# A change to a kernel

A Trainium2 kernel in raw Bass. Each change is traced through the code before it is run; then its result is given, and at the end why.

## The inputs

From the reference program:

~~~python
kernel_name = 'mk_decoder_preln_d2_seqx_r4_3b2358'
~~~

The reference program's inputs, by name, type and shape:

~~~text
x: float32 [16, 112, 512]
ctx_2048: float32 [16, 375, 512]
mask_BxSx4224_bf0: bool [16, 112, 1056]
L0_attn_weight_qkv: float32 [768, 512]
L0_attn_weight_proj: float32 [512, 512]
L0_xattn_ln_w: float32 [512]
L0_xattn_ln_b: float32 [512]
L0_xattn_wq: float32 [2048, 512]
L0_xattn_wq_scale: float32 []
L0_xattn_q_in_scale: float32 [512]
L0_xattn_wqx: float32 [2048, 512]
L0_xattn_wqx_scale: float32 []
L0_xattn_qx_in_scale: float32 [512]
L0_xattn_wk: float32 [1024, 512]
L0_xattn_wk_scale: float32 []
L0_xattn_k_in_scale: float32 [512]
L0_xattn_wv: float32 [1024, 512]
L0_xattn_wv_scale: float32 []
L0_xattn_v_in_scale: float32 [512]
L0_xattn_w_kv_x: float32 [2048, 512]
L0_xattn_qln_w: float32 [128]
L0_xattn_qln_b: float32 [128]
L0_xattn_kln_w: float32 [128]
L0_xattn_kln_b: float32 [128]
L0_xattn_qxln_w: float32 [128]
L0_xattn_qxln_b: float32 [128]
L0_xattn_kxln_w: float32 [128]
L0_xattn_kxln_b: float32 [128]
L0_xattn_wproj: float32 [512, 4096]
L0_xattn_proj_w_scale: float32 []
L0_xattn_proj_in_scale: float32 []
L0_xattn_proj_smooth: float32 [4096]
L0_ffn_gate_w: float32 [512, 8]
L0_ffn_w1: float32 [8, 512, 448]
L0_ffn_w2: float32 [8, 448, 512]
L0_ffn_w3: float32 [8, 512, 448]
L0_ffn_sw1: float32 [512, 448]
L0_ffn_sw2: float32 [448, 512]
L0_ffn_sw3: float32 [512, 448]
L0_ffn_expert_bias: float32 [8]
L1_attn_Wq: float32 [512, 512]
L1_attn_bq: float32 [512]
L1_attn_Wk: float32 [512, 512]
L1_attn_bk: float32 [512]
L1_attn_Wv: float32 [512, 512]
L1_attn_bv: float32 [512]
L1_attn_Wo: float32 [512, 512]
L1_attn_bo: float32 [512]
L1_xattn_wq: float32 [512, 512]
L1_xattn_wk: float32 [512, 512]
L1_xattn_wv: float32 [512, 512]
L1_xattn_wo: float32 [512, 512]
L1_ffn_W_up: float32 [2048, 512]
L1_ffn_W_gate: float32 [2048, 512]
L1_ffn_W_down: float32 [512, 2048]
~~~

## The kernel

This version passes the check below. Parts that the changes do not touch are left out, as marked.

~~~python
from contextlib import ExitStack
import concourse.bass as bass
from concourse import mybir
from concourse.alu_op_type import AluOpType as ALU
F32 = mybir.dt.float32
F32R = mybir.dt.float32r
BF16 = mybir.dt.bfloat16
U16 = mybir.dt.uint16
I32 = mybir.dt.int32
ACT = mybir.ActivationFunctionType
AX = mybir.AxisListType
P = 128
B = 16
S = 112
# ... lines 15 to 18 left out
def wait(eng, sem, value):
    if isinstance(value, int) and value <= 0:
        return
    eng.wait_ge(sem, value)
def product(pe, out, lhs, rhs, first, last):
# ... lines 24 to 28 left out
    for n, (a, b) in enumerate(pairs):
        mm = pe.matmul(out, a, b, start=first and n == 0, stop=last and n == len(pairs) - 1)
    return mm
class Core:
# ... lines 33 to 38 left out
        self.ps = [ctx.enter_context(nc.psum_tensor(f"bank{i}", [P, 512], F32)) for i in range(8)]
# ... lines 40 to 45 left out
    def sb(self, ctx, name, shape, dt):
        return ctx.enter_context(self.nc.sbuf_tensor(name, shape, dt))
# ... lines 48 to 128 left out
def small_head_attention(k, name, xt, NT, T, wq, wk, wv, wo, KC, head_of, v_at, mask,
                         bias_q=None, bias_k=None, bias_v=None, bias_o=None, store=None, ahead=None):
    nc, ps = k.nc, k.ps
    VN = wv[0].shape[2]
    scale = 32.0 ** -0.5
    names = ("z_ready", "zT_in_psum", "z_high", "z_low", "q_in_psum", "k_in_psum", "q_taken", "k_taken",
             "qT_in_psum", "kT_in_psum", "q_ready", "k_ready", "v_in_psum",
             "v_ready", "scores_in_psum", "scores_masked", "max_ready", "max_taken_off", "probs_ready", "sums_ready",
             "inverse_ready", "probsT_in_psum", "probsT_ready", "out_in_psum", "out_ready", "outT_in_psum",
             "out_high", "out_low", "y_in_psum", "y_biased", "x_done", "x_stored", "cleared",
             "next_stat", "next_centre", "next_vareps", "next_rooted", "ahead_landed")
    s = {n: k.sem(f"{name}_{n}") for n in names}
    with ExitStack() as ctx:
# ... lines 142 to 148 left out
        prob = k.sb(ctx, f"{name}_prob", [T, 4, 4, T], F32)
        probT = k.sb(ctx, f"{name}_probT", [T, 4, 4, T], F32)
# ... lines 151 to 169 left out
        def _(pe):
# ... lines 171 to 209 left out
            def step(t, one_more, two_more):
                first = isinstance(t, int) and t == 0
# ... lines 212 to 221 left out
                if not first:
# ... lines 223 to 227 left out
                if not first:
# ... lines 229 to 231 left out
                for r in range(4):
                    pe.wait_ge(s["probs_ready"], 4 * t + r + 1)
                    if r >= 2:
                        pe.wait_ge(s["probsT_ready"], 4 * t + r - 1)
                    elif r == 1 and one_more:
                        pe.wait_ge(s["k_ready"], t + 2)
                    for c in range(4):
                        mm = pe.transpose(tiled(5 - r % 2)[0:T, c, :], prob[:, r, c, :], ident[0:T, 0:T])
                    mm.then_inc(s["probsT_in_psum"], 1)
                wait(pe, s["x_done"], t)
                for r in range(4):
                    pe.wait_ge(s["probsT_ready"], 4 * t + r + 1)
                    for c in range(4):
                        h = head_of(r, c)
                        mm = pe.matmul(ps[7][0:T, 32 * h:32 * h + 32], probT[:, r, c, :],
# ... lines 247 to 263 left out
        def _(dve):
# ... lines 265 to 278 left out
            def add_out(t):
                dve.wait_ge(s["y_in_psum"], t + 1)
                dve.tensor_tensor(xt[:, t, :], ps[7][0:T, :], xt[:, t, :], ALU.add).then_inc(s["x_done"], 1)
                if bias_o is not None:
                    dve.wait_ge(s["x_done"], t + 1)
# ... lines 284 to 293 left out
            def step(t, one_more, two_more):
                first = isinstance(t, int) and t == 0
                dve.wait_ge(s["scores_in_psum"], t + 1)
                for r in range(4):
                    dve.tensor_tensor(prob[:, r], tiled(r)[0:T], mask[:, None, :].to_broadcast([T, 4, T]),
                                      ALU.add).then_inc(s["scores_masked"], 1)
                for r in range(4):
                    dve.wait_ge(s["scores_masked"], 4 * t + r + 1)
                    dve.tensor_reduce(top[:, r], prob[:, r], AX.X, ALU.max).then_inc(s["max_ready"], 1)
                if not first:
# ... lines 304 to 306 left out
                for r in range(4):
                    dve.wait_ge(s["probs_ready"], 4 * t + r + 1)
                    dve.tensor_reduce(total[:, r], prob[:, r], AX.X, ALU.add).then_inc(s["sums_ready"], 1)
                dve.wait_ge(s["sums_ready"], 4 * t + 4)
                dve.reciprocal(inverse[:], total[:]).then_inc(s["inverse_ready"], 1)
                if not first:
# ... lines 313 to 330 left out
                if not first and ahead is not None:
# ... lines 332 to 344 left out
        def _(pool):
            def step(t, one_more, two_more):
                for r in range(4):
                    pool.wait_ge(s["max_ready"], 4 * t + r + 1)
                    pool.tensor_tensor(prob[:, r], prob[:, r], top[:, r, :, None].to_broadcast([T, 4, T]),
# ... lines 350 to 361 left out
        def _(act):
# ... lines 363 to 389 left out
            def step(t, one_more, two_more):
# ... lines 391 to 394 left out
                for r in range(4):
# ... lines 396 to 398 left out
                    act.activation(prob[:, r], prob[:, r], ACT.Exp, scale=scale).then_inc(s["probs_ready"], 1)
                if one_more:
                    evacuate_qk(t + 1)
                for r in range(4):
                    act.wait_ge(s["probsT_in_psum"], 4 * t + r + 1)
                    act.activation(probT[:, r], tiled(5 - r % 2)[0:T], ACT.Copy).then_inc(s["probsT_ready"], 1)
# ... lines 405 to 424 left out
        if store is not None:
            @block.sync
            def _(sp):
                with sp.Fori(0, NT) as t:
                    sp.wait_ge(s["x_done"], t + 1)
                    sp.dma_start(store[t], xt[:, t, :]).then_inc(s["x_stored"], 16)
                sp.wait_ge(s["x_stored"], 16 * NT)
IN_SCALE = 0
W_SCALE = 16
PROJ_SCALE = 20
LN_W, LN_B = 22, 26
HEAD_LN = 30
SMOOTH = 38
COLUMNS = 70
KEYS = 375
HALF_HEADS = 8
FP8_MAX = 448.0
NT = S * B // P
def normed_attention(k, name, x, inputs, kinds, wq, wk, wv, wo, ln_q, ln_k, smooth_inverse, head_ln, ctxT_dram=None):
    nc, ps = k.nc, k.ps
    own = ctxT_dram is None
    KT, KN = (1, S) if own else (3, KEYS // 3)
    NK = KT * KN
    H, GR = HALF_HEADS, HALF_HEADS // 2
    HS = 4 if own else 1
    NS = H // HS
    AHEAD = 2
    SLOTS = 2 if own else 3
    U = 2 + 2 * KT
    LU = 2 + KT
    UNIT_BANK = [0, 1, 4, 0] if own else [n % 2 for n in range(U)]
    NEXT_AT = {t: t - 1 for t in range(1, 1 + LU)}
    KG = [[0, 1, 2, 3]] if own else [[0], [1], [2], [3]]
    TG = 2 + len(KG)
    TBANK = [2, 3, 4] if own else [6, 7, 5, 3, 2, 4]
    Y_BANK = 5 if own else 6
    NV = len(kinds)
    NQ = min(NV, 2)
    names = ("xq_landed", "xq_ready", "xv_landed", "xv_ready", "ctx_landed", "ctx_high", "ctx_low", "unit_in_psum", "stat", "centre", "vareps",
             "rooted", "normed", "v_ready", "turned_in_psum", "turned_ready", "scores_in_psum", "minus_max", "exp_done",
             "inverse", "probs_ready", "probsT_in_psum", "probsT_ready", "cat_in_psum", "cat_scaled", "cat_clipped",
             "cat_exponent", "cat_magic", "cat_shifted", "cat_rounded", "y_in_psum", "x_done")
    s = {n: k.sem(f"{name}_{n}") for n in names}
    with ExitStack() as ctx:
        def sb(n, shape, dt=F32):
            return k.sb(ctx, f"{name}_{n}", shape, dt)
        xq = sb("xq", [P, NV, DC, S], F32R)
        if not own:
            xq_raw = sb("xq_raw", [P, DC * S], BF16)
            ctx_raw = sb("ctx_raw", [P, DC, NK])
            ctx_part = [sb(f"ctx_part{i}", [P, DC, NK], F32R) for i in range(2)]
        stats = sb("stats", [P, LU, 4, 6])
        mv = sb("mv", [P, LU, 4, 2])
        ve = sb("ve", [P, LU, 4])
        rstd = sb("rstd", [P, LU, 4])
        qn = sb("qn", [S, H, P])
        kn = sb("kn", [KN, KT, GR, P])
        v = sb("v", [KN, KT, GR * P])
        qT = sb("qT", [P, H, S])
        kT = sb("kT", [P, GR, NK])
        carry = sb("carry", [1, 1])
        neg_max = sb("neg_max", [S, H])
        total = sb("total", [S, H])
        inverse = sb("inverse", [S, H])
        prob = sb("prob", [S, SLOTS, HS, NK])
        probT_rows = sb("probT", [P, 2, KT, 4 if own else 2, S])
        probT = probT_rows[0:KN]
        scaled = sb("scaled", [P, H, S])
        clipped = probT_rows[:, 0].rearrange("p j a t -> p (j a t)").bitcast(BF16).rearrange("p (h t) -> p h t", t=S) \
            if own else sb("clipped", [P, H, S], BF16)[:]
        magic = sb("magic", [P, H, S], BF16)
        catq = sb("catq", [P, H, S], F32R)
        block = ctx.enter_context(nc.Block())
        def over_loop(eng, step):
            step(0, True)
            with eng.Fori(1, B - 1) as b:
                step(b, True)
            step(B - 1, False)
        def unit_bank(n):
            return ps[UNIT_BANK[n]]
        def unit_rows(n):
# ... lines 506 to 511 stand in the diff
            return probT[:, pair % 2, j, :, :].rearrange("p a t -> p (a t)")
        if not own:
            @block.sync
            def _(sp):
                def load(b):
                    wait(sp, s["xq_ready"], b)
                    sp.dma_start(xq_raw[:], inputs[bass.ds(b, 1)].rearrange("b p n -> p (b n)"))\
                        .then_inc(s["xq_landed"], 16)
                    wait(sp, s["ctx_low"], b)
                    sp.dma_start(ctx_raw[:], ctxT_dram[b].rearrange("p (c n) -> p c n", c=DC)).then_inc(s["ctx_landed"], 16)
                load(0)
                with sp.Fori(1, B) as b:
                    load(b)
        @block.gpsimd
        def _(pool):
            def root(b, n):
                rows = unit_rows(n)
                pool.wait_ge(s["centre"], 4 * (LU * b + n + 1))
                pool.tensor_tensor(ve[0:rows, n, :], mv[0:rows, n, :, 1], k.eps[0:rows, 0:4], ALU.add)\
                    .then_inc(s["vareps"], 1)
                pool.wait_ge(s["vareps"], LU * b + n + 1)
                pool.tensor_tensor(rstd[0:rows, n, :], ve[0:rows, n, :], k.half[0:rows, 0:4], ALU.pow)\
                    .then_inc(s["rooted"], 1)
            def round_cat(b):
                pool.wait_ge(s["cat_magic"], b + 1)
                pool.tensor_tensor(scaled[:], clipped, magic[:], ALU.add).then_inc(s["cat_shifted"], 1)
                pool.wait_ge(s["cat_shifted"], b + 1)
                pool.tensor_tensor(catq[:], scaled[:], magic[:], ALU.subtract).then_inc(s["cat_rounded"], 1)
            def step(b, one_more):
                if one_more:
                    for n in range(LU):
                        root(b + 1, n)
                round_cat(b)
            for n in range(LU):
                root(0, n)
            over_loop(pool, step)
        @block.tensor
        def _(pe):
            def unit(b, n):
                bank = unit_bank(n)[0:unit_rows(n), :]
                if n == 0:
                    pe.wait_ge(s["xq_ready"], b + 1)
                if n == 2 and not own:
                    pe.wait_ge(s["ctx_low"], b + 1)
                if n == LU and own:
                    pe.wait_ge(s["xv_ready"], b + 1)
                last = max((m for m in range(n) if UNIT_BANK[m] == UNIT_BANK[n]), default=None)
                entry = b
                if last is None:
                    last, entry = max(m for m in range(U) if UNIT_BANK[m] == UNIT_BANK[n]), b - 1
                if last >= LU:
                    wait(pe, s["v_ready"], KT * entry + last - LU + 1)
                else:
                    wait(pe, s["normed"], LU * entry + last + 1)
                for c in range(DC):
                    if n < 2:
                        lhs, rhs = [xq[:, 0, c, :]], [h[:, c, n * 512:(n + 1) * 512] for h in wq]
                    else:
                        key = n < LU
                        j = (n - 2) % KT
                        rhs = [h[:, c, 0:512] for h in (wk if key else wv)]
                        lhs = [xq[:, 1 if key else 2, c, :]] if own else \
                            [h[:, c, j * KN:(j + 1) * KN] for h in ctx_part]
                    mm = product(pe, bank, lhs, rhs, c == 0, c == DC - 1)
                mm.then_inc(s["unit_in_psum"], 1)
            def turn(b):
                for g in range(2):
                    pe.wait_ge(s["normed"], LU * b + g + 1)
                    if not own:
                        wait(pe, s["cat_scaled"], 2 * b)
                    for h in range(4):
                        mm = pe.transpose(ps[TBANK[g]][:, h * S:(h + 1) * S], qn[:, 4 * g + h, :], k.ident[0:S, 0:S])
                    mm.then_inc(s["turned_in_psum"], 1)
                pe.wait_ge(s["normed"], LU * b + LU)
                for n, groups in enumerate(KG):
                    for i, g in enumerate(groups):
                        for j in range(KT):
                            at = (i * KT + j) * KN
                            mm = pe.transpose(ps[TBANK[2 + n]][:, at:at + KN], kn[:, j, g, :], k.ident[0:KN, 0:KN])
                    mm.then_inc(s["turned_in_psum"], 1)
            def project_out(b):
                pe.wait_ge(s["cat_rounded"], b + 1)
                for h in range(H):
                    mm = product(pe, ps[Y_BANK][0:S, :], [catq[:, h, :]], [w[:, h, :] for w in wo], h == 0, h == H - 1)
                mm.then_inc(s["y_in_psum"], 1)
            def scores(b, t):
                if t == 0:
                    pe.wait_ge(s["turned_ready"], TG * b + TG)
                if t >= 3:
                    pe.wait_ge(s["exp_done"], NS * b + t - 2)
                for i in range(HS):
                    h = HS * t + i
                    mm = pe.matmul(score_bank(t)[0:S, i * NK:(i + 1) * NK], qT[:, h, :], kT[:, h // 2, :],
                                   start=True, stop=True)
# ... lines 606 to 618 stand in the diff
                if pair == 0:
                    pe.wait_ge(s["v_ready"], KT * (b + 1))
                    if own:
                        wait(pe, s["cat_scaled"], 2 * b)
                    else:
                        wait(pe, s["x_done"], b)
                pe.wait_ge(s["probsT_ready"], NS * b + (2 * pair + 1) // HS + 1)
                at = (pair % 2) * 2 * S
                for j in range(KT):
                    mm = pe.matmul(ps[6 + pair // 2][:, at:at + 2 * S], v[:, j, pair * P:(pair + 1) * P],
                                   probsT_of(pair, j), start=j == 0, stop=j == KT - 1)
                if pair % 2:
                    mm.then_inc(s["cat_in_psum"], 1)
            def step(b, one_more):
                first = isinstance(b, int) and b == 0
                if own:
                    turn(b)
                    unit(b, LU)
                    scores(b, 0)
                    scores(b, 1)
                    if one_more:
                        unit(b + 1, 0)
                        unit(b + 1, 1)
                    turn_probs(b, 0)
                    if one_more:
# ... lines 644 to 657 stand in the diff
                    if not first:
                        project_out(b - 1)
                    for t in range(NS):
                        if t + AHEAD < NS:
                            scores(b, t + AHEAD)
# ... lines 663 to 674 stand in the diff
            def cast(b):
                if not own:
                    act.wait_ge(s["xq_landed"], 16 * b + 16)
                wait(act, s["unit_in_psum"], U * (b - 1) + LU)
                source = inputs[:, 0:2, bass.ds(b, 1)].rearrange("p v b c t -> p v (b c t)") if own else xq_raw[:, None, :]
                act.activation(xq[:, 0:NQ].rearrange("p v c t -> p v (c t)"), source, ACT.Copy).then_inc(s["xq_ready"], 1)
            def cast_for_values(b):
                wait(act, s["unit_in_psum"], U * b)
                act.activation(xq[:, 2].rearrange("p c t -> p (c t)"),
                               inputs[:, 2, bass.ds(b, 1)].rearrange("p b c t -> p (b c t)"), ACT.Copy)\
                    .then_inc(s["xv_ready"], 1)
            def split_ctx(b):
                act.wait_ge(s["ctx_landed"], 16 * b + 16)
                wait(act, s["unit_in_psum"], U * b)
                act.activation(ctx_part[0][:], ctx_raw[:], ACT.Copy).then_inc(s["ctx_high"], 1)
            def take_values(b, j):
                act.wait_ge(s["unit_in_psum"], U * b + LU + j + 1)
                act.activation(v[:, j, :], unit_bank(LU + j)[0:KN, :], ACT.Copy).then_inc(s["v_ready"], 1)
            def take_turned(b):
                for n in range(TG):
                    act.wait_ge(s["turned_in_psum"], TG * b + n + 1)
                    if n < 2:
                        out = qT[:, 4 * n:4 * n + 4, :].rearrange("p h t -> p (h t)")
                        at = ln_q
                    else:
                        out = kT[:, KG[n - 2][0]:KG[n - 2][-1] + 1, :].rearrange("p g t -> p (g t)")
                        at = ln_k
                    act.activation(out, ps[TBANK[n]][:, 0:out.shape[1]], ACT.Identity, scale=head_ln[:, at:at + 1],
                                   bias=head_ln[:, at + 1:at + 2]).then_inc(s["turned_ready"], 1)
            def exponential(b, t):
                act.wait_ge(s["minus_max"], NS * b + t + 1)
                if t >= SLOTS:
                    act.wait_ge(s["probsT_in_psum"], NS * b + t - SLOTS + 1)
                for i in range(HS):
                    h = HS * t + i
                    op = act.activation(prob[:, t % SLOTS, i, :], score_bank(t)[0:S, i * NK:(i + 1) * NK], ACT.Exp,
                                        bias=neg_max[:, h:h + 1], accum_out=total[:, h:h + 1])
                op.then_inc(s["exp_done"], 1)
            def take_probsT(b, t):
# ... lines 714 to 732 stand in the diff
                    if own:
                        cast_for_values(b + 1)
                    else:
                        split_ctx(b + 1)
                for t in range(NS):
                    if t + AHEAD < NS:
                        exponential(b, t + AHEAD)
                    take_probsT(b, t)
            act.preload_act_table(ACT.Exp)
            cast(0)
            if own:
                cast_for_values(0)
            else:
                split_ctx(0)
            over_loop(act, step)
        @block.vector
        def _(dve):
            def split_ctx(b):
                dve.wait_ge(s["ctx_high"], b + 1)
                dve.tensor_tensor(ctx_part[1][:], ctx_raw[:], ctx_part[0][:].bitcast(F32), ALU.subtract)\
                    .then_inc(s["ctx_low"], 1)
            def measure(b, n):
                rows = unit_rows(n)
                dve.wait_ge(s["unit_in_psum"], U * b + n + 1)
                for h in range(4):
                    dve.bn_stats(stats[0:rows, n, h, :], unit_bank(n)[0:rows, h * P:(h + 1) * P]).then_inc(s["stat"], 1)
            def aggregate(b, n):
                rows = unit_rows(n)
                dve.wait_ge(s["stat"], 4 * (LU * b + n + 1))
                dve.tensor_copy(carry[0:1, :], k.eps[0:1, 0:1])
                for h in range(4):
                    dve.bn_aggr(mv[0:rows, n, h, :], stats[0:rows, n, h, :]).then_inc(s["centre"], 1)
            def normalise(b, n):
                rows = unit_rows(n)
                if n == 0:
                    wait(dve, s["turned_in_psum"], TG * b)
                dve.wait_ge(s["rooted"], LU * b + n + 1)
                for h in range(4):
                    out = qn[:, 4 * n + h, :] if n < 2 else kn[:, n - 2, h, :]
                    op = dve.tensor_scalar(out, unit_bank(n)[0:rows, h * P:(h + 1) * P], mv[0:rows, n, h, 0:1],
                                           rstd[0:rows, n, h:h + 1], ALU.subtract, ALU.mult)
                op.then_inc(s["normed"], 1)
            def top(b, t):
                dve.wait_ge(s["scores_in_psum"], NS * b + t + 1)
                dve.tensor_reduce(neg_max[:, HS * t:HS * (t + 1)],
                                  score_bank(t)[0:S, 0:HS * NK].rearrange("p (h n) -> p h n", h=HS), AX.X, ALU.max,
                                  negate=True).then_inc(s["minus_max"], 1)
            def invert(b, t):
                dve.wait_ge(s["exp_done"], NS * b + t + 1)
                dve.reciprocal(inverse[:, HS * t:HS * (t + 1)], total[:, HS * t:HS * (t + 1)]).then_inc(s["inverse"], 1)
            def probabilities(b, t):
                dve.wait_ge(s["inverse"], NS * b + t + 1)
                slot = prob[:, t % SLOTS]
                if own:
                    dve.tensor_tensor(slot, slot, inverse[:, HS * t:HS * (t + 1), None].to_broadcast([S, HS, NK]),
                                      ALU.mult).then_inc(s["probs_ready"], 1)
                else:
                    dve.tensor_scalar(slot[:, 0, :], slot[:, 0, :], inverse[:, t:t + 1], None, ALU.mult)\
                        .then_inc(s["probs_ready"], 1)
            def scale_cat(b, i):
                dve.wait_ge(s["cat_in_psum"], 2 * b + i + 1)
                if i == 0:
                    wait(dve, s["cat_rounded"], b)
                dve.tensor_tensor(scaled[:, 4 * i:4 * i + 4, :], ps[6 + i][:, 0:4 * S].rearrange("p (h t) -> p h t", t=S),
                                  smooth_inverse[:, 4 * i:4 * i + 4, None].to_broadcast([P, 4, S]), ALU.mult)\
                    .then_inc(s["cat_scaled"], 1)
            def round_cat(b):
                dve.wait_ge(s["cat_scaled"], 2 * b + 2)
                dve.tensor_scalar(clipped, scaled[:], FP8_MAX, -FP8_MAX, ALU.min, ALU.max).then_inc(s["cat_clipped"], 1)
                dve.wait_ge(s["cat_clipped"], b + 1)
                dve.tensor_scalar(magic[:].bitcast(U16), clipped.bitcast(U16), 0x7F80, 0x7F80,
                                  ALU.bitwise_and, ALU.bitwise_and).then_inc(s["cat_exponent"], 1)
                dve.wait_ge(s["cat_exponent"], b + 1)
                dve.tensor_scalar(magic[:], magic[:], 2.0 ** -6, 1.5 * 2.0 ** 20, ALU.max, ALU.mult)\
                    .then_inc(s["cat_magic"], 1)
            def add_out(b):
                dve.wait_ge(s["y_in_psum"], b + 1)
                dve.tensor_tensor(x[:, b, :], ps[Y_BANK][0:S, :], x[:, b, :], ALU.add).then_inc(s["x_done"], 1)
            def step(b, one_more):
                first = isinstance(b, int) and b == 0
# ... lines 813 to 816 left out
                if own:
# ... lines 818 to 829 left out
                    if not first:
# ... lines 831 to 834 left out
                else:
# ... lines 836 to 839 left out
                    if not first:
                        add_out(b - 1)
                    for t in range(NS):
                        if t + AHEAD < NS:
                            top(b, t + AHEAD)
                        if 1 <= t and t + 1 < NS:
# ... lines 846 to 857 left out
            if not own:
                split_ctx(0)
            for n in range(LU):
# ... lines 861 to 865 left out
            dve.wait_ge(s["x_done"], B)
def cross_attention_layer(k, x, io, x1, phase, xq, products_of):
    raw_scale, in_inverse, ln_cols, smooth_inverse, proj_scale, head_ln = products_of
    if True:
        for half in range(2):
            name = f"{phase}{half}"
            opening = name == "self0"
            with ExitStack() as weights:
# ... lines 874 to 884 left out
                first = (16 if phase == "cross" else 0) + HALF_HEADS * half
                for h in range(0, HALF_HEADS, 2):
                    n = first + h
# ... lines 888 to 894 left out
                normed_attention(k, name, x, xq, kinds, [h[:, :, 0:1024] for h in w],
                                 [h[:, :, 1024:1536] for h in w], [h[:, :, 1536:2048] for h in w],
                                 [h[:] for h in wo], 0 if phase == "self" else 4, 2 if phase == "self" else 6,
                                 smooth_inverse[:, first:first + HALF_HEADS], head_ln,
# ... lines 899 to 910 left out
UP_COLS = DC * HID
# ... lines 912 to 933 left out
def expert_layer(k, x, io):
    nc, ps = k.nc, k.ps
# ... lines 936 to 963 left out
    with ExitStack() as ctx:
# ... lines 965 to 991 left out
        before = sb("before", [S, S])
# ... lines 993 to 1018 left out
        def _(sp):
            def load_weights(n):
                part, j = CHUNKS[n]
                wait(sp, s["w_low"], n - RAW + 1)
                at = {"U": 0, "G": UP_COLS, "D": 2 * UP_COLS}[part]
                cols = slice(at, at + chunk_cols(n))
# ... lines 1025 to 1030 left out
            def load_rows(i):
                if is_shared(i):
                    at = shared_rows(i)
                    for b in range(at // S, (at + SLOT - 1) // S + 1):
                        sp.wait_ge(z_stored[b % 8], 16 * (b // 8 + 1))
                    src = z_dram[at:at + SLOT, :]
# ... lines 1037 to 1043 left out
            def store_rows(i):
                sp.wait_ge(s["y_ready"], i + 1)
                if is_shared(i):
                    at = shared_rows(i)
                    dst = ysh_dram[at:at + SLOT, :]
# ... lines 1049 to 1454 left out
def wide_attention_layer(k, x, io, stream, magnitudes):
    nc, ps = k.nc, k.ps
    JN, J = KEYS // 3, 3
    NK = KEYS + S
    names = ("w_high", "w_low", "z_ready", "zT_in_psum", "z_high", "z_low", "ctxT_landed", "ctx_landed", "q_in_psum",
             "k_in_psum", "q_taken", "k_taken", "qT_in_psum", "kT_in_psum", "v_in_psum", "q_ready", "k_ready", "v_ready",
             "scores_in_psum", "minus_max", "exp_done", "inverse_ready", "probsT_in_psum", "probsT_ready", "out_in_psum",
             "out_ready", "outT_in_psum", "out_high", "out_low", "y_in_psum", "x_done", "mlp_landed", "mlp_summed",
             "next_stat", "next_centre", "next_vareps", "next_rooted", "ahead_landed")
    s = {n: k.sem(f"wide_{n}") for n in names}
    with ExitStack() as ctx:
# ... lines 1466 to 1478 left out
        prob = sb("prob", [S, NK])
        probT = sb("probT", [JN, J + 1, S])
# ... lines 1481 to 1496 left out
        def _(sp):
# ... lines 1498 to 1506 left out
            for m in range(MLP_SLOTS):
                at = (1 + m) * MLP_COLS
                sp.dma_start(stream[:, at:at + MLP_COLS], io["L1f"][m]).then_inc(s["ahead_landed"], 16)
# ... lines 1510 to 1519 left out
        def _(pe):
# ... lines 1521 to 1541 left out
            def project_out(b):
                wait(pe, s["x_done"], b)
# ... lines 1544 to 1548 left out
            def step(b, one_more, two_more):
                first = isinstance(b, int) and b == 0
# ... lines 1551 to 1561 left out
                if not first:
                    transpose_out(b - 1)
                if one_more:
                    rows(b + 1, 0, wq, "q_in_psum")
                    rows(b + 1, 1, wk, "k_in_psum")
                    wait(pe, s["probsT_ready"], 2 * b)
                    turn(b + 1, 4, q, "q_taken", "qT_in_psum")
                    turn(b + 1, 0, key, "k_taken", "kT_in_psum")
                if not first:
# ... lines 1571 to 1574 left out
                for j in range(J + 1):
                    n = JN if j < J else S
                    mm = pe.transpose(tiled(4)[0:n, j, :], prob[:, j * JN:j * JN + n], k.ident[0:S, 0:S])
# ... lines 1578 to 1583 left out
                pe.wait_ge(s["probsT_ready"], 2 * b + 2)
                wait(pe, s["out_ready"], b)
                for j in range(J + 1):
                    n = JN if j < J else S
                    mm = pe.matmul(ps[5][0:S, :], probT[0:n, j, :], ctx_rows[:, j, :] if j < J else v[:],
# ... lines 1589 to 1606 left out
        def _(act):
# ... lines 1608 to 1635 left out
            def step(b, one_more, two_more):
# ... lines 1637 to 1640 left out
                act.activation(prob[:], ps[3][0:S, 0:NK], ACT.Exp, bias=neg_max[:], accum_out=total[:])\
# ... lines 1642 to 1646 left out
                act.activation(probT[:, 0:J, :], tiled(4)[0:JN, 0:J, :], ACT.Copy).then_inc(s["probsT_ready"], 1)
                act.activation(probT[0:S, J, :], tiled(4)[0:S, J, :], ACT.Copy).then_inc(s["probsT_ready"], 1)
# ... lines 1649 to 1665 left out
        def _(dve):
# ... lines 1667 to 1681 left out
            def add_out(b):
                dve.wait_ge(s["y_in_psum"], b + 1)
                dve.tensor_tensor(x[:, b, :], ps[7][0:S, :], x[:, b, :], ALU.add).then_inc(s["x_done"], 1)
            def measure_next(b):
                dve.wait_ge(s["x_done"], b + 1)
# ... lines 1687 to 1693 left out
            def step(b, one_more, two_more):
                first = isinstance(b, int) and b == 0
                dve.wait_ge(s["scores_in_psum"], b + 1)
                dve.tensor_reduce(neg_max[:], ps[3][0:S, 0:NK], AX.X, ALU.max, negate=True).then_inc(s["minus_max"], 1)
                if not first:
# ... lines 1699 to 1703 left out
                if not first:
# ... lines 1705 to 1725 left out
MLP_COLS = 3 * D
MLP_SLOTS = 4
def ternary_mlp_layer(k, x, io, stream, magnitudes):
    nc, ps = k.nc, k.ps
    GB = 4
    G = B // GB
    names = ("z_ready", "zT_in_psum", "z_high", "z_low", "up_in_psum", "gate_in_psum", "silu_ready", "h_ready",
             "h_high", "h_low", "y_in_psum", "x_done", "x_stored", "sum_ready", "total_in_psum", "mean_ready",
# ... lines 1734 to 1736 left out
    with ExitStack() as ctx:
# ... lines 1738 to 1755 left out
        def raw(m, n):
            at = (1 + m % MLP_SLOTS) * MLP_COLS + n * D
            return stream[:, at:at + D]
        @block.tensor
        def _(pe):
            def down(g, m):
                n = MC * g + m
                pe.wait_ge(s["h_low"], n + 1)
                for j in range(GB):
                    if m == 0:
                        wait(pe, s["x_done"], GB * (g - 1) + j + 1)
# ... lines 1767 to 1776 left out
            def step(g, one_more):
                for m in range(MC):
# ... lines 1779 to 1781 left out
                    for at, bank, sem, used in ((0, 0, "up_in_psum", "silu_ready"),
# ... lines 1783 to 1787 left out
                        for c in range(DC):
                            mm = product(pe, ps[bank + m % 2][:, 0:N], [signs[:, m, at + c * P:at + (c + 1) * P]],
# ... lines 1790 to 1827 left out
        def _(dve):
# ... lines 1829 to 1848 left out
            def step(g, one_more):
# ... lines 1850 to 1853 left out
                first = isinstance(g, int) and g == 0
                for m in range(MC):
# ... lines 1856 to 1858 left out
                    if first and m + 2 < MC:
# ... lines 1860 to 1870 left out
                for j in range(GB):
                    dve.scalar_tensor_tensor(out=x[:, GB * g + j, :], in0=ps[4 + j][0:S, :], scalar=neg_scale[0:S, 2:3],
                                             in1=x[:, GB * g + j, :], op0=ALU.mult, op1=ALU.add).then_inc(s["x_done"], 1)
# ... lines 1874 to 1889 left out
        def _(sp):
            for m in range(MLP_SLOTS, MC):
                sp.wait_ge(s["sign"], 3 * (m - MLP_SLOTS) + 3)
                at = (1 + m % MLP_SLOTS) * MLP_COLS
                sp.dma_start(stream[:, at:at + MLP_COLS], io["L1f"][m]).then_inc(landed[m % MLP_SLOTS], 16)
            with sp.Fori(0, B) as b:
                sp.wait_ge(s["x_done"], b + 1)
# ... lines 1897 to 1980 left out
def first_layer(k, xt, x1, xq, xq_dram, wqkv, wo, mask4, ident16, in_inverse, ln_cols, zeros):
    nc, ps = k.nc, k.ps
    T = P
    names = ("z_ready", "zT_in_psum", "z_high", "z_low", "q_in_psum", "kv_in_psum", "q_taken", "kv_taken",
             "qT_in_psum", "kT_in_psum", "q_ready", "k_ready", "scores_in_psum", "minus_max", "exp_done",
             "inverse_ready", "probsT_in_psum", "probsT_ready", "out_in_psum", "out_ready", "outT_in_psum", "out_high",
             "out_low", "y_in_psum", "x_done", "x_stored", "cleared", "stat1", "centre1", "vareps1", "rooted1", "z1_ready",
# ... lines 1988 to 1990 left out
    with ExitStack() as ctx:
# ... lines 1992 to 1999 left out
        prob = sb("prob", [T, 4, 4, T])
        probT = sb("probT", [T, 4, 4, T])
# ... lines 2002 to 2024 left out
        def _(sp):
            sp.dma_start(k.zs_dram.rearrange("(t p) d -> p t d", p=P),
                         zeros[:, None, :].to_broadcast([P, SPARSE, D])).then_inc(s["cleared"], 16)
            for t in range(NT):
                sp.wait_ge(s["x_done"], t + 1)
# ... lines 2030 to 2054 left out
        def _(pe):
            def transpose_z(t):
                pe.wait_ge(s["z_ready"], t + 1)
                wait(pe, s["probsT_ready"], 4 * (t - 2) + 3)
# ... lines 2059 to 2061 left out
            def project_qkv(t):
                pe.wait_ge(s["z_low"], t + 1)
                wait(pe, s["probsT_ready"], 4 * (t - 1))
# ... lines 2065 to 2100 left out
            def transpose_probs(t):
                for r in range(4):
                    pe.wait_ge(s["exp_done"], 4 * t + r + 1)
                    if r >= 2:
                        pe.wait_ge(s["probsT_ready"], 4 * t + r - 1)
                    elif t + 1 < NT:
                        pe.wait_ge(s["kv_taken" if r == 0 else "k_ready"], t + 2)
                    for c in range(4):
                        mm = pe.transpose(tiled(5 - r % 2)[:, c, :], prob[:, r, c, :], k.ident[:])
                    mm.then_inc(s["probsT_in_psum"], 1)
            def weigh_values(t):
                wait(pe, s["x_done"], t)
                for r in range(4):
                    pe.wait_ge(s["probsT_ready"], 4 * t + r + 1)
                    for c in range(4):
                        h = 4 * r + c
                        mm = pe.matmul(ps[7][:, 32 * h:32 * h + 32], probT[:, r, c, :],
                                       kv[:, t % 2, P + 32 * r:P + 32 * r + 32], start=True, stop=True)
                mm.then_inc(s["out_in_psum"], 1)
# ... lines 2120 to 2134 left out
            for t in range(NT):
# ... lines 2136 to 2146 left out
                weigh_values(t)
# ... lines 2148 to 2156 left out
        def _(act):
# ... lines 2158 to 2172 left out
            def exponential(t, r):
                act.wait_ge(s["minus_max"], 4 * t + r + 1)
                wait(act, s["probsT_in_psum"], 4 * (t - 1) + r + 1)
                for c in range(4):
                    op = act.activation(prob[:, r, c, :], tiled(r)[:, c, :], ACT.Exp, bias=neg_max[:, r, c:c + 1],
                                        accum_out=total[:, r, c:c + 1])
                op.then_inc(s["exp_done"], 1)
            def take_probsT(t, r):
                act.wait_ge(s["probsT_in_psum"], 4 * t + r + 1)
                act.activation(probT[:, r], tiled(5 - r % 2), ACT.Copy).then_inc(s["probsT_ready"], 1)
# ... lines 2183 to 2220 left out
        def _(dve):
# ... lines 2222 to 2238 left out
            def add_out(t):
                dve.wait_ge(s["y_in_psum"], t + 1)
                dve.tensor_tensor(xt[:, t, :], ps[7][:], xt[:, t, :], ALU.add).then_inc(s["x_done"], 1)
# ... lines 2242 to 2253 left out
            def measure_rows(t):
                dve.wait_ge(s["x_done"], t + 1)
# ... lines 2256 to 2327 left out
def decoder(nc, io):
    with ExitStack() as top:
# ... lines 2330 to 2335 left out
        with ExitStack() as cross:
# ... lines 2337 to 2340 left out
            with ExitStack() as ctx:
                xq = k.sb(ctx, "xq_self", [P, 3, B, DC, S], BF16)
                first = ctx.enter_context(ExitStack())
                w = [k.sb(first, f"a0_qkv{i}", [P, DC, 768], F32R) for i in range(2)]
                wo = [k.sb(first, f"a0_o{i}", [P, DC, D], F32R) for i in range(2)]
                mask4 = k.sb(first, "a0_mask4", [P, 4 * P], BF16)
                ident16 = k.sb(first, "a0_ident16", [P, P], BF16)
                zeros = k.sb(first, "a0_zeros", [P, D], F32)
# ... lines 2349 to 2354 left out
                first.close()
# ... lines 2356 to 2421 left out
~~~

## The check

Each version is built for the chip and then run in the instruction-level simulator with its race detector on. The run must end, and the outputs must be finite and agree with the reference within bounds. A version can fail by a data race, a semaphore race, a deadlock, NaN or inf, wrong values, a read of memory that it has not written, or a refusal by the build. The simulator fills memory that was never written with NaN and refuses most reads of bytes that still belong to an earlier tile. The race detector takes semaphore waits and drains, with what follows from them, as order. Queue order serves between TensorE's matmuls and transposes, except in the row-tile case below; on another engine it does not order a compute instruction's write after an earlier compute instruction's read, whatever the distance. It also counts as data races, when nothing orders them, two engines on one PSUM bank and 32-partition quadrant, reads included; two matmuls from different row tiles of one tiling mode into one bank and quadrant; and two Pool instructions in which different Q7 cores both read or both write the same 16 partitions, the cores being counted from each operand's start partition. A wait on an engine's compute instruction covers its earlier compute instructions. Most reads of SBUF or PSUM bytes last written under another tensor's name are refused, padding included.

## Change 1, to the kernel above

~~~diff
--- before.py
+++ after.py
@@ -506,6 +506,10 @@
             return S if n < 2 else KN
         def score_bank(t):
             return ps[2 + t % 3]
+        def probs_bank(t):
+            if own:
+                return ps[5] if t == 0 else ps[2]
+            return ps[4] if t == NS - 1 else ps[5]
         def probsT_of(pair, j):
             if own:
                 return probT[:, pair // 2, 0, 2 * (pair % 2):2 * (pair % 2) + 2, :].rearrange("p a t -> p (a t)")
@@ -606,13 +610,15 @@
                 mm.then_inc(s["scores_in_psum"], 1)
             def turn_probs(b, t):
                 pe.wait_ge(s["probs_ready"], NS * b + t + 1)
-                wait(pe, s["probsT_ready"], NS * b + t)
-                if own and t == 0:
-                    wait(pe, s["x_done"], b - 1)
+                if own:
+                    if t == 0:
+                        wait(pe, s["x_done"], b - 1)
+                else:
+                    wait(pe, s["probsT_ready"], NS * b + min(t, NS - 2))
                 for i in range(HS):
                     for j in range(KT):
                         at = (i * KT + j) * S
-                        mm = pe.transpose(ps[5][0:KN, at:at + S], prob[:, t % SLOTS, i, j * KN:(j + 1) * KN],
+                        mm = pe.transpose(probs_bank(t)[0:KN, at:at + S], prob[:, t % SLOTS, i, j * KN:(j + 1) * KN],
                                           k.ident[0:S, 0:S])
                 mm.then_inc(s["probsT_in_psum"], 1)
             def weigh_values(b, pair):
@@ -644,14 +650,16 @@
                         unit(b + 1, 2)
                     turn_probs(b, 1)
                     if not first:
-                        pe.wait_ge(s["probsT_ready"], NS * b + 2)
+                        pe.wait_ge(s["probsT_ready"], NS * b + 1)
                         project_out(b - 1)
                     for pair in range(GR):
                         weigh_values(b, pair)
                 else:
                     unit(b, LU)
+                    if not first:
+                        weigh_values(b - 1, GR - 1)
+                    unit(b, LU + 1)
                     turn(b)
-                    unit(b, LU + 1)
                     unit(b, LU + 2)
                     scores(b, 0)
                     scores(b, 1)
@@ -663,12 +671,13 @@
                         if one_more and t in NEXT_AT:
                             unit(b + 1, NEXT_AT[t])
                         turn_probs(b, t)
-                        if t >= 2 and t % 2 == 0:
-                            weigh_values(b, t // 2 - 1)
-                    weigh_values(b, GR - 1)
+                        if t >= 3 and t % 2 == 1:
+                            weigh_values(b, (t - 3) // 2)
             for n in range(LU):
                 unit(0, n)
             over_loop(pe, step)
+            if not own:
+                weigh_values(B - 1, GR - 1)
             project_out(B - 1)
         @block.scalar
         def _(act):
@@ -714,19 +723,19 @@
                 act.wait_ge(s["probsT_in_psum"], NS * b + t + 1)
                 if own:
                     wait(act, s["cat_shifted"], b)
-                    act.activation(probT[:, t, 0].rearrange("p a t -> p (a t)"), ps[5][0:KN, 0:HS * S],
+                    act.activation(probT[:, t, 0].rearrange("p a t -> p (a t)"), probs_bank(t)[0:KN, 0:HS * S],
                                    ACT.Copy).then_inc(s["probsT_ready"], 1)
                 else:
-                    act.activation(probT[:, (t // 2) % 2, :, t % 2, :], ps[5][0:KN, 0:KT * S].rearrange(
+                    act.activation(probT[:, (t // 2) % 2, :, t % 2, :], probs_bank(t)[0:KN, 0:KT * S].rearrange(
                         "p (j t) -> p j t", t=S), ACT.Copy).then_inc(s["probsT_ready"], 1)
             def step(b, one_more):
                 if one_more:
                     cast(b + 1)
                 if not own:
                     take_values(b, 0)
+                    take_values(b, 1)
                 take_turned(b)
-                for j in range(0 if own else 1, KT):
-                    take_values(b, j)
+                take_values(b, KT - 1)
                 exponential(b, 0)
                 exponential(b, 1)
                 if one_more:
~~~

### Trace

1. The diff, in order.
 - `probs_bank` is new. Self (`own`) uses ps[5] for t=0 and ps[2] for t=1. Cross uses ps[5] for t=0..6 and ps[4] for t=7.
 - `turn_probs`: self drops its `probsT_ready` wait. Cross waits for `NS*b + min(t, 6)`. The transpose writes `probs_bank(t)`.
 - PE `step`, self: the wait before `project_out` drops from 2b+2 to 2b+1.
 - PE `step`, cross: `weigh_values(b - 1, 3)` now follows `unit(b, LU)`. `unit(b, LU+1)` moves in front of `turn(b)`.
 - The cross loop weighs pairs 0, 1, 2 at t=3, 5, 7. Pair 3 goes to the next step, or after the loop for the last batch.
 - ACT: `take_probsT` reads `probs_bank(t)`. Cross takes values 0 and 1 before `take_turned`, and 2 after it.

2. Constants. Self: KT=1, HS=4, NS=2, SLOTS=2, U=4, LU=3, TBANK [2,3,4], Y_BANK 5. Cross: KT=3, KN=125, NK=375, HS=1, NS=8, SLOTS=3, U=8, LU=5, UNIT_BANK alternates 0 and 1, TBANK [6,7,5,3,2,4], Y_BANK 6. Score banks are 2, 3, 4 by t%3.

3. Self, ps[2] as the second transpose bank. Could `turn_probs(b, 1)` overwrite scores of t=0 still being read? It waits `probs_ready` 2b+2. That comes from `probabilities(b, 1)`, which waits `inverse`, itself behind `exp_done` 2b+2. That covers ACT's earlier read of ps[2] by `exponential(b, 0)`. The DVE read by `top(b, 0)` increments `minus_max`, which that exponential waited for. Closed.

4. Self, ps[2] is next written by `turn(b+1)` with g=0, which waits only `normed`. Has ACT finished reading the t=1 probabilities? `weigh_values(b, 2)` waits `probsT_ready` for 2b + 5//4 + 1 = 2b+2 on the same PE queue, before that turn. For b=0 the value is 2, for b=15 it is 32. Closed by `pe.wait_ge(s["probsT_ready"], NS * b + (2 * pair + 1) // HS + 1)`.

5. Self, ps[5]. `project_out(b-1)` writes it after waiting 2b+1, which is ACT's copy of t=0; t=1 no longer uses that bank. The following `turn_probs(b+1, 0)` waits `x_done` for b, so `add_out(b-1)` has read it. The dropped wait `NS*b+t` at t=0 was 2b, and the weighing of batch b-1 has already waited 2(b-1)+2 = 2b. At t=1 the bank differs, so nothing is lost. Transpose widths are 4*112 = 448 fp32 columns, inside one bank. Closed.

6. Cross, ps[4] at t=7. Score users of ps[4] are t=2 and t=5. `turn_probs(b, 7)` waits `probs_ready` 8b+8, behind `exp_done` 8b+8, which covers both reads. The `min` gives 8b+6. Bank 5 then still has its t=6 copy outstanding, but t=7 does not touch it. At t=6 the wait is 8b+6, as bank 5 requires; at t=0 it is 8b.
 The next ps[4] writer is `turn(b+1)`, through TBANK[5], after `weigh_values(b, 3)` has waited 8b+8. The same wait covers bank 5. Closed.

7. Cross, probT slots. Slot 0 is reused at t=4. Is pair 0 read by then? PE issues pair 0 at t=3, and ACT's copy of t=4 waits `probsT_in_psum` 8b+5, raised by the later `turn_probs(b, 4)`. Slot 1 at t=6 is behind pair 1 at t=5 likewise. In the next batch, slot 0 at t=0 is behind pair 2, and slot 1 at t=2 is behind the deferred pair 3. An increment on a PE matmul or transpose covers the PE matmuls and transposes before it.

8. Cross, ps[6] and ps[7] around the deferral. `weigh_values(b-1, 3)` gives the second `cat_in_psum` of batch b-1, value 2b. `turn(b)` comes later and waits `cat_scaled` 2b before writing ps[6], so the DVE's reads of both banks are over. Would that cycle? `unit(b, 5)` in front needs `normed` 5b+4 and `unit(b, 6)` needs 5b+5, both from DVE work for the next batch. Where `scale_cat` stands among the DVE calls is left out, in lines 846 to 857; likewise for its first half, whose pair 1 moves from t=4 to t=5. No cycle appears in the printed lines.

9. Cross, unit order. `unit(b, 7)` on bank 1 waits `v_ready` for 3b+1, raised by `take_values(b, 0)`. ACT's `take_values(b, 1)` waits `unit_in_psum` 8b+7, which PE now raises before `turn(b)`. ACT reaches `take_turned` only after that, so the two queues agree and no hang arises here.

10. The other operand of the deferred matmul is `v[:, j, pair * P:(pair + 1) * P]`. There is a single `v` of shape [KN, KT, GR*P], with no slot per batch. Who overwrites it? `act.activation(v[:, j, :], unit_bank(LU + j)[0:KN, :], ACT.Copy)`, all 512 columns, after `act.wait_ge(s["unit_in_psum"], U * b + LU + j + 1)`.
 Take b=1. PE issues `unit(1, 5)`, whose last matmul raises `unit_in_psum` to 14, then `weigh_values(0, 3)`, which reads v[:, 0, 384:512], v[:, 1, ...] and v[:, 2, ...] of batch 0. `take_values(1, 0)` waits 8+5+0+1 = 14. That increment comes from work in front of the weighing, so it says nothing about those reads.

11. Does another wait on ACT order it? ACT's order is `take_probsT(0, 7)`, which raises `probsT_ready` to 8, then `cast(2)`, waiting `xq_landed` and `unit_in_psum` 13, then `take_values(1, 0)`. The step body is printed, and none of these waits `cat_in_psum` or anything behind it. The weighing itself needs `probsT_ready` 8, from ACT's immediately preceding copy, so it runs beside ACT's next instructions. Nothing orders the PE read of v[:, 0, 384:512] with the ACT write of v[:, 0, :]. The Trainium skill's overview page says that engines run independently and synchronize only through semaphores.

12. Check of the neighbours. v[:, 1] is rewritten after `unit_in_psum` 15, raised by `unit(1, 6)` behind the weighing, so it is ordered. v[:, 2] is later still. Only the j=0 block is exposed, for b=1 through 15. The final `weigh_values(B - 1, 3)` has no later `take_values` in the same call. The old order had pair 3 in front of `unit(b, LU)`, so the same wait covered it.

13. Forecast. The self changes close. In cross attention, the deferred weighing of pair 3 reads `v` while ACT may already be replacing its first key block with the next batch's values. No semaphore connects the two, so a race detector should flag it on any schedule at b=1. Wrong values are possible from the same overlap, but the unordered pair is met first. A hang through the unseen DVE placement remains a smaller possibility.

Verdict before the run: it fails with a data race (chance of passing: 4 in 100).

### Result

The version failed with a data race.

~~~text
RaceCondition: Single-core race (core 0)
WRITE(cross0_v) without proper synchronization with prior op READ(cross0_v) which is PE instruction #4244, but this WRITE is only synchronized with PE instructions through #4243.
Prior Instruction I-6216 :  PE Matmult wait:S[cross0_probsT_ready]>=R[PE_tmp_6213] out=[dt.float32@bank7_set+224:[[512, 128], [1, 224]]] in=[dt.float32@cross0_probT_set+672:[[1344, 125], [1, 224]], dt.float32@cross0_v_set+384:[[1536, 125], [1, 128]]] start_tensor_calc=True stop_tensor_calc=False tile_size=(128, 128) tile_position=(0, 0) 
Current Instruction I-6731 : ACT Activation wait:S[cross0_unit_in_psum]>=R[Activation_tmp_6728] out=[dt.float32@cross0_v_set:[[1536, 125], [1, 512]]] in=[dt.float32@bank1_set:[[512, 125], [1, 512]], 0, 1, 0] func=ActivationFunctionType.Copy  update:S[cross0_v_ready]++1
~~~

## Trying a fix

Steps 10 and 11 found this. PE #4244 is the j=0 matmul of `weigh_values(0, 3)`, reading cross0_v from 384; I-6731 is `take_values(1, 0)`, whose `unit_in_psum` wait reaches only #4243, the end of `unit(1, 5)`. ACT needs `cat_in_psum` 2b before v[:, 0]; that keeps the deferral.

~~~diff
--- before.py
+++ after.py
@@ -698,4 +698,6 @@
                 act.activation(ctx_part[0][:], ctx_raw[:], ACT.Copy).then_inc(s["ctx_high"], 1)
             def take_values(b, j):
+                if not own and j == 0:
+                    wait(act, s["cat_in_psum"], 2 * b)
                 act.wait_ge(s["unit_in_psum"], U * b + LU + j + 1)
                 act.activation(v[:, j, :], unit_bank(LU + j)[0:KN, :], ACT.Copy).then_inc(s["v_ready"], 1)
~~~

Pairs 1 and 3 each raise `cat_in_psum`, so 2b covers all three reads of the deferred weighing; at b=0 the wait vanishes. No cycle arises: `take_probsT(b - 1, 7)` precedes the wait, and `unit(b, 5)` needs no values of batch b. The failing run had already completed `unit(1, 5)` before pair 3, so the left-out DVE order likely permits it. A later fault hidden by the first race is the main remaining risk. Chance of passing: 87 in 100.

The patched version passed the check.

The run confirms that waiting for `cat_in_psum` 2b closes the reported race and that the deferral and unit order build and end in the simulator; the patched version was not run on a chip. The patch cures the fault. The increment sits on the last matmul of pair 3, so the copy into `v[:, 0, :]` also waits for the j=1 and j=2 matmuls, which do not read that block. The try's word that the DVE order likely permits the deferral rested on left-out lines. No other printed place needs mending.

## Why change 1 failed

A wait for a count that a compute instruction raises orders a write after that instruction, after the compute work in front of it in its engine's queue, and after what that work had waited for. It does not by itself cover work issued behind that instruction. The rule comes from the message and from the Trainium skill's architecture page: engines synchronize only through semaphores. Before the change, the weighing of pair 3 stood in front of `unit(b, LU)`, so the wait on the unit's increment protected `v` as well. A chip is exposed to the same overlap, with wrong values possible; not run there.

The trace in hindsight. Steps 10 and 11 decided it. Step 12 correctly limits the exposure to j=0, since counts 15 and 16 come from units issued after the weighing. Step 8 left the placement of `scale_cat` open, as its lines are left out. The patched version keeps the deferral and the unit order, so the result settles that they do not deadlock in the simulator. It likewise supports the closings of steps 3 to 7 for the checker. Step 13 names wrong values as possible; no run shows them.

To carry over. When a read moves later in its engine's queue, recheck every wait that guards the overwriting of its operands, to see that the awaited increment still comes after the read or is otherwise ordered after it: here the count 14 was raised in front of the moved read of `v`.
